# A change to a kernel

A Trainium2 kernel in raw Bass. Each change is traced through the code before it is run; then its result is given, and at the end why.

## The kernel

This version passes the check below. Parts that the changes do not touch are left out, as marked.

~~~python
from contextlib import ExitStack
import numpy as np
# ... lines 3 to 8 stand in the diff
P = 128
IMGS, TOKS, D = 32, 324, 256
PATCHES, TEXT = 196, 128
KC = 768 // P
DC = D // P
HALF = PATCHES // 2
NSTATE = 16
# ... lines 16 to 18 left out
class Stage:
# ... lines 20 to 26 left out
    def sb(self, name, shape, dt=F32):
        return self.ctx.enter_context(self.nc.sbuf_tensor(f"{self.tag}_{name}", shape, dt))
    def ps(self, name, shape):
        return self.ctx.enter_context(self.nc.psum_tensor(f"{self.tag}_{name}", shape, F32))
    def sem(self, name):
        return self.ctx.enter_context(self.nc.semaphore(f"{self.tag}_{name}"))
    def block(self):
        return self.ctx.enter_context(self.nc.Block())
def taps_stage(nc, T, kpad):
    with Stage(nc, "taps") as s:
        par = s.sb("par", [P, 4, DC, NSTATE])
        om = s.sb("om", [P, DC, 1])
        sg = s.sb("sg", [P, 2, DC, NSTATE])
# ... lines 40 to 46 left out
        def _(sp):
# ... lines 48 to 56 left out
        def _(act):
            act.wait_ge(loaded, 80)
            act.activation(sg[:], par[:, 0:2], ACT.Tanh, scale=0.5).then_inc(tanhs, 1)
        @block.vector
        def _(dve):
# ... lines 62 to 85 left out
def embed_stage(nc, T, h0, xn_t):
    with Stage(nc, "emb") as s:
        w1 = s.sb("w1", [P, KC, D])
        w2 = s.sb("w2", [P, DC, D])
# ... lines 90 to 95 left out
        ht = s.sb("ht", [P, 3, D])
        st, mv = s.sb("st", [P, 3, 6]), s.sb("mv", [P, 3, 2])
# ... lines 98 to 100 left out
        ln = s.sb("ln", [P, 6, 3])
        xn = s.sb("xn", [P, 3, D])
# ... lines 103 to 106 left out
        (weights, patches_in, text_in, hid_done, hid_silu, emb_done, ht_ready, init, stats, aggr, rstd, pool_step,
         normed, tr_done, xnt_ready, h0_out, xnt_out) = [s.sem(n) for n in (
# ... lines 109 to 115 left out
        def _(sp):
            for dst, src in ((w1[:], T["tok_W1"].rearrange("(k p) n -> p k n", p=P)),
# ... lines 118 to 123 left out
                sp.dma_start(dst, src).then_inc(weights, 16)
            sp.wait_ge(init, 4)
            with sp.Fori(0, IMGS) as i:
# ... lines 127 to 130 left out
                sp.dma_start(ht[:, 2, :], T["txt"][i]).then_inc(text_in, 16)
# ... lines 132 to 134 left out
        def _(pe):
# ... lines 136 to 152 left out
            def turn(n):
                pe.wait_ge(normed, 3 * n)
                pe.wait_ge(xnt_ready, 2 * n - 2)
# ... lines 156 to 170 left out
        def _(act):
            act.sem_inc(hid_silu, 2)
            act.sem_inc(xnt_ready, 2)
# ... lines 174 to 176 left out
            def silu(i):
                act.wait_ge(hid_done, i + 2)
                act.wait_ge(emb_done, i + 1)
                for f in range(DC):
                    act.activation(g[:, f, :], hid[:, f, :], ACT.Silu, bias=b1[:, f:f + 1]).then_inc(hid_silu, 1)
            def store_rows(i):
                act.wait_ge(ht_ready, i + 2)
                act.wait_ge(text_in, 16 * i + 16)
                act.dma_start(h0[i, 0:PATCHES, :].rearrange("(j p) d -> p j d", j=2),
                              ht[0:HALF, 0:2, :]).then_inc(h0_out, 16)
                act.dma_start(h0[i, PATCHES:TOKS, :], ht[:, 2, :]).then_inc(h0_out, 16)
            def affine(n):
                act.wait_ge(tr_done, n)
                act.wait_ge(xnt_out, 16 * n - 16)
                for c in range(DC):
                    act.activation(xnt[:, c, :], tr[c][:, 0:TOKS], ACT.Identity, bias=lnb[:, c:c + 1],
                                   scale=lnw[:, c:c + 1]).then_inc(xnt_ready, 1)
                act.wait_ge(xnt_ready, 2 * n)
# ... lines 195 to 205 left out
        def _(dve):
            dve.memset(ht[:], 0.0).then_inc(init, 1)
            dve.memset(neg[:], -0.5).then_inc(init, 1)
            dve.memset(eps[:], EPS).then_inc(init, 1)
            dve.sem_inc(init, 1)
# ... lines 211 to 213 left out
            dve.wait_ge(init, 4)
            with dve.Fori(0, IMGS) as i:
# ... lines 216 to 222 left out
                for j in range(3):
                    dve.bn_stats(st[:, j, :], ht[:, j, :]).then_inc(stats, 1)
# ... lines 225 to 227 left out
                for j in range(3):
                    dve.bn_aggr(mv[:, j, :], st[:, j, :]).then_inc(aggr, 1)
                dve.wait_ge(rstd, i + 2)
                dve.wait_ge(tr_done, i + 1)
                for j in range(3):
                    dve.tensor_scalar(xn[:, j, :], ht[:, j, :], mv[:, j, 0:1], ln[:, 5, j:j + 1],
                                      ALU.subtract, ALU.mult).then_inc(normed, 1)
        @block.gpsimd
        def _(pool):
# ... lines 237 to 240 left out
            pool.wait_ge(init, 4)
            with pool.Fori(0, IMGS) as i:
                pool.wait_ge(aggr, 3 * i + 3)
                pool.wait_ge(normed, 3 * i + 3)
                norm_chain(pool, mv, neg, eps, ln, pool_step, 6 * i).then_inc(rstd, 1)
def norm_chain(pool, mv, neg, eps, ln, step, base):
    var = mv[:, :, 1]
    pool.tensor_tensor(ln[:, 0, :], var, eps[:], ALU.add).then_inc(step, 1)
    pool.wait_ge(step, base + 1)
    pool.tensor_tensor(ln[:, 1, :], ln[:, 0, :], neg[:], ALU.pow).then_inc(step, 1)
    pool.wait_ge(step, base + 2)
    pool.tensor_tensor(ln[:, 2, :], ln[:, 1, :], ln[:, 1, :], ALU.mult).then_inc(step, 1)
    pool.wait_ge(step, base + 3)
    pool.tensor_tensor(ln[:, 3, :], ln[:, 2, :], var, ALU.mult).then_inc(step, 1)
    pool.wait_ge(step, base + 4)
    pool.tensor_tensor(ln[:, 3, :], ln[:, 3, :], eps[:], ALU.add).then_inc(step, 1)
    pool.wait_ge(step, base + 5)
    pool.tensor_tensor(ln[:, 4, :], ln[:, 3, :], neg[:], ALU.pow).then_inc(step, 1)
    pool.wait_ge(step, base + 6)
    return pool.tensor_tensor(ln[:, 5, :], ln[:, 4, :], ln[:, 1, :], ALU.mult)
def ema_stage(nc, T, kpad, xn_t, mx):
    QD = 4
    GQ = GROUPS // QD
    with Stage(nc, "ema") as s:
# ... lines 265 to 274 left out
        def _(sp):
# ... lines 276 to 286 left out
        def _(pool):
            pool.memset(toep[:], 0.0).then_inc(cleared, 1)
        @block.scalar
        def _(act):
# ... lines 291 to 295 left out
            for n, (dh, bc, k) in enumerate(work):
# ... lines 297 to 300 left out
                act.activation(o[:, t % 2].rearrange("p t (k d) -> p k d t", k=8)[:, k],
                               banks[n % 4][0:TC].rearrange("p g (j t) -> p (g j) t", j=4), ACT.Silu).then_inc(silu_done, 1)
        @block.tensor
        def _(pe):
            pe.wait_ge(toep_in, 64)
            for n, (dh, bc, k) in enumerate(work):
# ... lines 307 to 319 left out
EXPERTS = 8
MU, SIGMA = 0.707107, 0.282095
ERF_SCALE = 1.0 / (SIGMA * 2.0 ** 0.5)
COLS = 12
GRP = TOKS // COLS
N = COLS * IMGS
class Chain:
    def __init__(self, eng, sem, base):
        self.eng, self.sem, self.at = eng, sem, base
# ... lines 329 to 332 left out
def mix_stage(nc, T, h0, mx, h2):
    with Stage(nc, "mix") as s:
# ... lines 335 to 342 left out
        rot = s.sb("rot", [P, 4])
        trig = s.sb("trig", [P, 2, IMGS])
# ... lines 345 to 354 stand in the diff
        ebase = s.sb("ebase", [P, 3 * EXPERTS])
        ht, mt = s.sb("ht", [P, 3, D]), s.sb("mt", [P, 3, D])
        st, mv, ln = s.sb("st", [P, 3, 6]), s.sb("mv", [P, 3, 2]), s.sb("ln", [P, 6, 3])
        x1, xn, hx = s.sb("x1", [P, 3, D]), s.sb("xn", [P, 3, D]), s.sb("hx", [P, 3, D])
        mxt, xnt = s.sb("mxt", [P, DC, N]), s.sb("xnt", [P, DC, N])
        zt, rt = s.sb("zt", [P, N]), s.sb("rt", [P, 4, N])
        qt, kt = s.sb("qt", [P, N]), s.sb("kt", [P, N])
# ... lines 362 to 364 left out
        hrt = s.sb("hrt", [P, 4, N])
# ... lines 366 to 369 left out
        xft = s.sb("xft", [P, DC, N])
        lg = s.sb("lg", [P, 3, EXPERTS + 1])
        rs = s.sb("rs", [P, 3, 3])
        ex = s.sb("ex", [P, 2, 3, EXPERTS])
        pr = s.sb("pr", [P, 3, EXPERTS])
        cmp = s.sb("cmp", [P, 2, 3, EXPERTS * EXPERTS])
# ... lines 376 to 383 stand in the diff
        down = s.ps("down", [P, 2, 512])
        names = ("weights init rot_step bias_done ht_in mt_in stats aggr rstd pool_step x1_ready xn_ready hx_ready "
# ... lines 386 to 397 stand in the diff
        loads = [(ident[:], T["ident"]), (lnw[:], T["ln_w"]), (lnb[:], T["ln_b"]),
                 (wv[:], T["wv"].rearrange("(c p) n -> p c n", p=P)),
                 (wzr[:], T["wzr"].rearrange("(c p) n -> p c n", p=P)),
                 (wuh[:], T["wuh"].rearrange("(c p) n -> p c n", p=P)),
# ... lines 402 to 418 stand in the diff
                    sp.dma_start(ht[IMGS * b:IMGS * (b + 1)],
                                 h0.rearrange("t (g j b) d -> g b t j d", j=3, b=4)[n, b]
# ... lines 421 to 424 left out
            sp.wait_ge(h2_out, 64 * GRP + 64)
        @block.tensor
        def _(pe):
            pe.wait_ge(weights, LOADED)
            def turn_in(n):
                pe.wait_ge(mt_in, 16 * n + 16)
                pe.wait_ge(xft_ready, 2 * n + 2)
                pe.wait_ge(hr_ready, 3 * n + 3)
                pe.wait_ge(route_step, NROUTE * n + 1)
                for c in range(DC):
                    for j in range(3):
                        mm = pe.transpose(bank[c][:, j * P:(j + 1) * P], mt[:, j, c * P:(c + 1) * P], ident[:])
                mm.then_inc(mt_turned, 1)
                pe.wait_ge(xn_ready, 3 * n + 3)
                pe.wait_ge(pre_ready, 3 * n + 3)
                for c in range(DC):
                    for j in range(3):
                        mm = pe.transpose(bank[2 + c][:, j * P:(j + 1) * P], xn[:, j, c * P:(c + 1) * P], ident[:])
                mm.then_inc(xn_turned, 1)
            def z_r(n, q):
                if q == 0:
                    pe.wait_ge(mxt_ready, 2 * n + 4)
                if q == 2:
                    pe.wait_ge(xnt_ready, 2 * n + 4)
                if q == 4:
                    pe.wait_ge(zr_silu, 5 * n + 1)
                for c in range(DC):
                    mm = pe.matmul(bank[q % 4][:, 0:N], wzr[:, c, q * P:(q + 1) * P], mxt[:, c, :],
                                   start=c == 0, stop=c == DC - 1)
                mm.then_inc(zr_done, 1)
            def scores(n):
                pe.wait_ge(qk_ready, 2 * n + 4)
                pe.wait_ge(zr_silu, 5 * n + 2)
                for j in range(3):
                    for b in range(4):
                        o = j * P + b * IMGS
                        mm = pe.matmul(bank[1][b * IMGS:(b + 1) * IMGS, j * IMGS:(j + 1) * IMGS],
                                       kt[:, o:o + IMGS], qt[:, o:o + IMGS], start=True, stop=True)
                mm.then_inc(sc_done, 1)
            def values(n):
                pe.wait_ge(zr_silu, 5 * n + 5)
                for j, k in enumerate((0, 2, 3)):
                    for c in range(DC):
                        mm = pe.matmul(bank[k][:, :], xnt[:, c, j * P:(j + 1) * P], wv[:, c, :],
                                       start=c == 0, stop=c == DC - 1)
                    mm.then_inc(v_done, 1)
            def attend(n):
                pe.wait_ge(at_ready, 4 * n + 4)
                pe.wait_ge(v_ready, 3 * n + 6)
                for j, k in enumerate((1, 0, 2)):
                    for f in range(4):
                        mm = pe.matmul(bank[k][:, f * P:(f + 1) * P], v[:, j, f * P:(f + 1) * P], at[:, j, :],
                                       start=True, stop=True)
                    mm.then_inc(av_done, 1)
            def update(n):
                for j, k in enumerate((3, 1, 0)):
                    pe.wait_ge(hr_ready, 3 * n + 6)
                    for c in range(DC):
                        pe.matmul(bank[k][:, :], mxt[:, c, j * P:(j + 1) * P], wuh[:, c, :], start=c == 0, stop=False,
                                  skip_group_check=True)
                    for f in range(4):
                        mm = pe.matmul(bank[k][:, D:], hrt[:, f, j * P:(j + 1) * P], wh[:, f, :],
                                       start=False, stop=f == 3, skip_group_check=True)
                    mm.then_inc(uh_done, 1)
            def turn_out(n):
                pe.wait_ge(xf_ready, 3 * n + 3)
                pe.wait_ge(pre_ready, 3 * n + 6)
                for c, k in enumerate((0, 2)):
# ... lines 493 to 495 left out
            def router(n):
                pe.wait_ge(xft_ready, 2 * n + 4)
                for j in range(3):
                    for c in range(DC):
                        mm = pe.matmul(bank[1][:, 16 * j:16 * j + EXPERTS + 1], xft[:, c, j * P:(j + 1) * P],
                                       wr[:, c, :], start=c == 0, stop=c == DC - 1)
                mm.then_inc(rt_done, 1)
# ... lines 503 to 528 stand in the diff
                for q in range(5):
                    z_r(n, q)
                scores(n)
                values(n)
                attend(n)
# ... lines 534 to 558 stand in the diff
            pe.matmul(bank[0][:, 0:IMGS], rotb[:, :, :].rearrange("p a b -> p (a b)"), rotated[:, 0, :],
                      start=True, stop=True).then_inc(bias_done, 1)
            pe.wait_ge(init, INIT)
            attention(0)
            router(0)
            with pe.Fori(0, GRP - 1) as m:
                body(m, m + 1)
# ... lines 566 to 571 stand in the diff
                act.wait_ge(mt_turned, n + 2)
                act.wait_ge(uh_done, 3 * n + 3)
                for c in range(DC):
                    act.activation(mxt[:, c, :], bank[c][:, 0:N], ACT.Copy).then_inc(mxt_ready, 1)
                act.wait_ge(xn_turned, n + 2)
                act.wait_ge(v_done, 3 * n + 3)
                for c in range(DC):
                    act.activation(xnt[:, c, :], bank[2 + c][:, 0:N], ACT.Identity, bias=lnb[:, c:c + 1],
                                   scale=lnw[:, c:c + 1]).then_inc(xnt_ready, 1)
            def evac_zr(n, q):
# ... lines 582 to 584 left out
                if q == 1:
                    act.wait_ge(hr_ready, 3 * n + 3)
                act.activation(zt[:] if q == 0 else rt[:, q - 1, :], bank[q % 4][:, 0:N], ACT.Silu,
                               bias=bzr[:, q:q + 1]).then_inc(zr_silu, 1)
            def silu_v(n):
                act.wait_ge(av_done, 3 * n + 3)
                for j in range(3):
                    act.wait_ge(vb_ready, 3 * n + j + 1)
                    act.activation(v[:, j, :], v[:, j, :], ACT.Silu).then_inc(v_ready, 1)
            def act_uh(n):
                for j in range(3):
                    act.wait_ge(pre_ready, 3 * n + j + 4)
                    act.activation(uh[:, j, 0:D], uh[:, j, 0:D], ACT.Tanh, scale=0.5).then_inc(uh_act, 1)
                    act.activation(uh[:, j, D:], uh[:, j, D:], ACT.Silu).then_inc(uh_act, 1)
            def evac_out(n):
# ... lines 600 to 605 stand in the diff
                act.activation(gate[:], lg[:, :, EXPERTS:], ACT.Tanh,
# ... lines 607 to 615 stand in the diff
                    act.dma_start(h2.rearrange("t (g j b) d -> g b t j d", j=3, b=4)[m, b],
                                  acc[IMGS * b:IMGS * (b + 1)]).then_inc(h2_out, 16)
            def attention(n):
                evac_in(n)
                for q in range(5):
                    evac_zr(n, q)
                silu_v(n)
                act_uh(n)
                evac_out(n)
# ... lines 625 to 645 stand in the diff
            attention(0)
            with act.Fori(0, GRP - 1) as m:
                body(m, m + 1)
            for e in range(9):
                silu_e(GRP - 1, e)
            store(GRP - 1)
# ... lines 652 to 661 stand in the diff
            pool.memset(eps[:], EPS).then_inc(init, 1)
            pool.memset(ebase[:], float(np.float32(np.e))).then_inc(init, 1)
            pool.memset(at[:], 0.0).then_inc(init, 1)
            pool.sem_inc(init, 1)
            pool.wait_ge(init, INIT)
            def rsqrt1(n):
                pool.wait_ge(aggr, 3 * n + 3)
                pool.wait_ge(hx_ready, n + 1)
# ... lines 670 to 678 stand in the diff
                pool.tensor_tensor(ln2[:, 1, :], ln2[:, 0, :], neg[:], ALU.pow).then_inc(rstd2, 1)
            def exps(n):
                pool.wait_ge(route_step, NROUTE * n + 4)
                pool.tensor_tensor(ex[:, 1].rearrange("p j e -> p (j e)"), ebase[:],
# ... lines 683 to 695 stand in the diff
            one(dve.scalar_tensor_tensor(rotated[:, 0, :], trig[:, 0, :], rot[:, 0:1], rotated[:, 1, :],
                                         ALU.mult, ALU.add))
            one(dve.tensor_scalar(rotated[:, 1, :], trig[:, 1, :], rot[:, 3:4], None, ALU.mult))
            one(dve.scalar_tensor_tensor(rotated[:, 2, :], trig[:, 0, :], rot[:, 2:3], rotated[:, 1, :],
                                         ALU.mult, ALU.add))
            one(dve.tensor_copy(rotb[:], rotated[:, 2:3, :].broadcast_to([P, 4, IMGS])))
            one(dve.tensor_tensor(buh[:, D:], buh[:, D:], bh[:], ALU.add))
            dve.wait_ge(bias_done, 1)
            dve.tensor_scalar(biasc[:, 0, :], bank[0][:, 0:IMGS], ERF_SCALE, -MU * ERF_SCALE,
# ... lines 705 to 711 stand in the diff
                dve.wait_ge(rstd, n + 1)
                dve.wait_ge(stats, 3 * n + 3)
# ... lines 714 to 728 stand in the diff
                dve.wait_ge(zr_silu, 5 * n + 1)
                dve.wait_ge(sc_done, n + 1)
                dve.tensor_scalar(qt[:], zt[:], qk[:, 0:1], qk[:, 2:3], ALU.mult, ALU.add).then_inc(qk_ready, 1)
                dve.tensor_scalar(kt[:], zt[:], qk[:, 1:2], qk[:, 3:4], ALU.mult, ALU.add).then_inc(qk_ready, 1)
            def erf(n):
# ... lines 734 to 751 left out
                dve.wait_ge(av_done, 3 * n + 3)
# ... lines 753 to 757 left out
            def bias_v(n):
                dve.wait_ge(av_done, 3 * n + 3)
                for j, k in enumerate((0, 2, 3)):
                    dve.wait_ge(v_done, 3 * n + j + 4)
                    dve.tensor_tensor(v[:, j, :], bank[k][:, :], bv[:], ALU.add).then_inc(vb_ready, 1)
            def times_r(n):
                dve.wait_ge(uh_done, 3 * n + 3)
                for j, k in enumerate((1, 0, 2)):
                    dve.wait_ge(av_done, 3 * n + j + 4)
                    dve.tensor_tensor(hrt[:, :, j * P:(j + 1) * P], bank[k][:, :].rearrange("p (f l) -> p f l", f=4),
                                      rt[:, :, j * P:(j + 1) * P], ALU.mult).then_inc(hr_ready, 1)
            def bias_uh(n):
                dve.wait_ge(h1_ready, n + 1)
                for j, k in enumerate((3, 1, 0)):
                    dve.wait_ge(uh_done, 3 * n + j + 4)
                    dve.tensor_tensor(uh[:, j, :], bank[k][:, :], buh[:], ALU.add).then_inc(pre_ready, 1)
            def combine(n):
                dve.wait_ge(uh_act, 6 * n + 12)
                dve.wait_ge(sum_done, 27 * n + 3)
                u, c = uh[:, :, 0:D], uh[:, :, D:]
                step = Chain(dve, comb_step, 2 * n)
# ... lines 779 to 785 stand in the diff
                dve.wait_ge(stats2, 3 * n + 3)
# ... lines 787 to 792 stand in the diff
                    dve.tensor_scalar(xf[:, j, :], h1[:, j, :], mv2[:, j, 0:1], ln2[:, 1, j:j + 1],
                                      ALU.subtract, ALU.mult).then_inc(xf_ready, 1)
            def route(n):
                dve.wait_ge(rt_done, n + 1)
                step = Chain(dve, route_step, NROUTE * n + 1)
                E3 = [P, 3, EXPERTS]
                dve.wait_ge(gate_tanh, n + 1)
                step(dve.tensor_copy(lg[:], bank[1][:, 0:48].rearrange("p (j x) -> p j x", j=3)[:, :, 0:EXPERTS + 1]))
                step(dve.tensor_reduce(rs[:, 0, :], lg[:, :, 0:EXPERTS], AX.X, ALU.max))
                step(dve.tensor_tensor(ex[:, 0], lg[:, :, 0:EXPERTS], rs[:, 0, :].unsqueeze(2).broadcast_to(E3), ALU.subtract))
                dve.wait_ge(exp_done, n + 2)
# ... lines 804 to 806 left out
                EE = [P, 3, EXPERTS, EXPERTS]
                other = pr[:].unsqueeze(2).broadcast_to(EE)
                own = pr[:].unsqueeze(3).broadcast_to(EE)
                gt, eq = (cmp[:, k].rearrange("p j (a b) -> p j a b", a=EXPERTS) for k in range(2))
                dve.tensor_tensor(gt, other, own, ALU.is_gt)
                step(dve.tensor_tensor(eq, other, own, ALU.is_equal))
                step(dve.tensor_tensor(cmp[:, 1], cmp[:, 1], lower[:].broadcast_to([P, 3, EXPERTS * EXPERTS]), ALU.mult))
                step(dve.tensor_tensor(cmp[:, 0], cmp[:, 0], cmp[:, 1], ALU.add))
                step(dve.tensor_reduce(rank[:], gt, AX.X, ALU.add))
                dve.wait_ge(sum_done, 27 * n + 27)
                step(dve.scalar_tensor_tensor(comb[:, :, 0:EXPERTS], rank[:], 1.5, pr[:], ALU.is_lt, ALU.mult))
                dve.wait_ge(gate_tanh, n + 2)
                dve.tensor_scalar(comb[:, :, EXPERTS:], gate[:], 0.5, 0.5, ALU.mult, ALU.add).then_inc(comb_ready, 1)
            def add_expert(m, e):
                dve.wait_ge(down_done, 9 * m + e + 2)
                if e == 0:
                    dve.wait_ge(comb_ready, m + 2)
                    dve.wait_ge(h2_out, 64 * m + 64)
                else:
                    dve.wait_ge(sum_done, 27 * m + 3 * e + 27)
                for j in range(3):
                    dve.scalar_tensor_tensor(acc[:, j, :], down[:, j // 2, (j % 2) * D:(j % 2 + 1) * D],
                                             comb[:, j, e:e + 1], (h1 if e == 0 else acc)[:, j, :],
                                             ALU.mult, ALU.add).then_inc(sum_done, 1)
# ... lines 831 to 870 stand in the diff
HEADS, HD, R = 8, 64, 32
INNER = HEADS * HD
# ... lines 873 to 876 left out
SPAN = sum(WIDTHS)
TURN = 6.283185
ROUND = 1.5 * 2.0 ** 23
PREP = "tA0 tA1 gates ang x0 x1 x2 dd Csh Bsh d0 d1 d2 d3 lt Ga Gb C B z0 z1 z2".split()
AHEAD = ((2,), (3,), (4, 5), (6,), (7,), (), (), (), ())
TAIL = "og0 og1 og2 og3 wo0 wo1 wo2 xe0 xe1 re0 re1 re2".split()
# ... lines 883 to 885 left out
        self.sem, self.per = stage.sem(name), per
# ... lines 887 to 889 left out
    def before(self, n, k=None):
# ... lines 891 to 900 left out
def scan_stage(nc, T, h2, lam_d, out):
    with Stage(nc, "scan") as s:
# ... lines 903 to 915 left out
        ht, res = s.sb("ht", [TC, 3, D]), s.sb("res", [TC, 3, D])
        st, mv, ln = s.sb("st", [TC, 3, 6]), s.sb("mv", [TC, 3, 2]), s.sb("ln", [TC, 2, 3])
        xn, xnt = s.sb("xn", [TC, 3, D]), s.sb("xnt", [P, DC, TOKS])
# ... lines 919 to 958 left out
        weights, init, ffs = s.sem("weights"), s.sem("init"), s.sem("ffs")
        block = s.block()
        INIT = 7
# ... lines 962 to 965 left out
        def before(eng, name, n, k=None):
# ... lines 967 to 971 left out
        def was_read(eng, ring, n, name):
            _, _, read, k = ring.at(name)
            eng.wait_ge(read.sem, read.now(n, k))
        def read_before(eng, ring, n, name):
            _, _, read, k = ring.at(name)
            eng.wait_ge(read.sem, read.before(n, k))
        def used_before(eng, ring, n, name):
            _, full, _, k = ring.at(name)
# ... lines 980 to 1002 left out
        def _(sp):
            for dst, src in loads:
                sp.dma_start(dst, src).then_inc(weights, 16)
            def load(n):
                before(sp, "xn_ready", n)
                sp.dma_start(ht[:], h2[n].rearrange("(j p) d -> p j d", p=TC)).then_inc(S["ht_in"].sem, 16)
# ... lines 1009 to 1027 left out
            def body(n, i, t, f):
                if t is not None:
                    load_res(t)
                if n is not None:
                    load(n)
                if f is not None:
                    store(f)
                if n is not None:
                    shift(n)
                    spread(n)
            sp.wait_ge(init, INIT)
# ... lines 1039 to 1041 left out
        def _(pe):
            pe.wait_ge(weights, LOADED)
            pe.wait_ge(init, INIT)
            pe.wait_ge(ffs, 5)
            def fill(ring, n, name, matmuls, after=()):
                bank, full, read, k = ring.at(name)
                latest = {read: k - 1}
                for piece in after:
                    _, _, other, m = ring.at(piece)
# ... lines 1051 to 1108 left out
            def scores(i, h):
                if h == 0:
                    was_read(pe, prep, i, "C")
                    was_read(pe, prep, i, "B")
                wait(pe, "a_done", 8 * i + 8 + h)
                r = slice(64 * (h % 2), 64 * (h % 2) + 64)
                for j in range(3):
                    o = 0 if j < 2 else WIDTHS[1]
                    mm = pe.matmul(rot[0:TC, min(j, 1), o:o + WIDTHS[j]], kr[r, h // 2, j * TC:(j + 1) * TC],
                                   qr[r, h // 2, j * TC:], start=True, stop=True)
                mm.then_inc(S["rot_done"].sem, 1)
# ... lines 1120 to 1158 left out
            def body(n, i, t, f):
# ... lines 1160 to 1219 left out
        def _(act):
            act.wait_ge(ffs, 4)
            act.activation(ff[:, 0], ff[:, 2], ACT.Sin, scale=TURN).then_inc(ffs, 1)
            act.wait_ge(init, INIT)
            def copy_turned(n, c):
                bank, read = filled(act, prep, n, f"tA{c}")
                act.activation(xnt[:, c, :], bank[:, 0:TOKS], ACT.Copy).then_inc(read, 1)
# ... lines 1227 to 1241 left out
            def copy_x(n, j):
# ... lines 1243 to 1247 left out
                act.activation(x[:, j, :], bank[0:TC, :], ACT.Copy).then_inc(read, 1)
            def copy_shared(n, name, dst):
                bank, read = filled(act, prep, n, name)
                act.activation(dst[:], bank[0:NSH, 0:TOKS], ACT.Copy).then_inc(read, 1)
            def copy_g(n, name, o, w):
                bank, read = filled(act, prep, n, name)
                before(act, "a_done", n)
                act.activation(gsh[:, o:o + w], bank[0:TC, 0:w], ACT.Copy).then_inc(read, 1)
# ... lines 1256 to 1261 left out
            def silu_z(n, j):
                before(act, "og_ready", n, j + 1)
                bank, read = filled(act, prep, n, f"z{j}")
                act.activation(zs[:, j, :], bank[0:TC, :], ACT.Silu).then_inc(read, 1)
# ... lines 1266 to 1274 left out
            def copy_tail(t, name, dst):
                bank, read = filled(act, tail, t, name)
                act.activation(dst, bank[:, 0:TOKS], ACT.Copy).then_inc(read, 1)
# ... lines 1278 to 1285 left out
            def body(n, i, t, f):
# ... lines 1287 to 1337 left out
        def _(pool):
            for sig in Signal.every:
                pool.sem_inc(sig.sem, sig.per)
            pool.memset(neg[:], -0.5).then_inc(init, 1)
            pool.memset(eps[:], EPS).then_inc(init, 1)
            pool.memset(ones[:], 1.0).then_inc(init, 1)
            pool.memset(xs[:], 0.0).then_inc(init, 1)
            pool.sem_inc(init, 1)
            pool.wait_ge(init, INIT)
# ... lines 1347 to 1373 left out
            def body(n, i, t, f):
                if n is not None:
                    rsqrt(n, "aggr", "xn_ready", mv, ln, "rs_step", "rstd")
                if t is not None:
                    rsqrt(t, "aggr2", "xe_ready", mv2, ln2, "rs_step2", "rstd2")
                if n is not None:
                    beta_x(n)
                    gamma_x(n)
                    d_x(n)
            run(pool, body)
        @block.vector
        def _(dve):
# ... lines 1386 to 1392 left out
            dve.sem_inc(init, 2)
            dve.wait_ge(init, INIT)
            def stats_of(n, src, st_, mv_, stats, aggr, rstd):
                before(dve, rstd, n)
                for j in range(3):
                    dve.bn_stats(st_[:, j, :], src[:, j, :]).then_inc(S[stats].sem, 1)
# ... lines 1399 to 1402 left out
            def norm(n, src, dst, mv_, ln_, rstd, ready):
                now(dve, rstd, n)
                for j in range(3):
                    dve.tensor_scalar(dst[:, j, :], src[:, j, :], mv_[:, j, 0:1], ln_[:, 1, j:j + 1],
                                      ALU.subtract, ALU.mult).then_inc(S[ready].sem, 1)
            def gates(n):
                before(dve, "al_exp", n)
                before(dve, "gate_tanh", n)
                bank, _ = filled(dve, prep, n, "gates")
                step = Chain(dve, S["g_step"].sem, NG * n + NG)
                gv = bank[0:TC, 0:72].rearrange("p (j g) -> p j g", g=24)
                _, _, read, _ = prep.at("gates")
# ... lines 1415 to 1419 left out
            def softplus(n):
                a, _, w, b, r, s_, s2, p = (gx[:, k] for k in range(8))
# ... lines 1422 to 1453 left out
            def angle(n, q):
# ... lines 1455 to 1459 left out
                bank, _ = filled(dve, prep, n, f"d{q}")
# ... lines 1461 to 1465 left out
            def reduce_angles(n):
                now(dve, "turns", n)
                dve.tensor_scalar(th[:, 1], th[:, 0], ROUND, ROUND, ALU.add, ALU.subtract).then_inc(S["r_step"].sem, 1)
                now(dve, "r_step", n)
                dve.tensor_tensor(th[:, 2], th[:, 0], th[:, 1], ALU.subtract).then_inc(S["angles"].sem, 1)
            def copy_lam(n):
                bank, _ = filled(dve, prep, n, "lt")
# ... lines 1473 to 1520 left out
            def residual(t, j):
# ... lines 1522 to 1524 left out
                bank, _ = filled(dve, tail, t, f"wo{j}")
# ... lines 1526 to 1536 left out
            def body(n, i, t, f):
# ... lines 1538 to 1610 left out
    T = {"patches": x.transpose(0, 2, 1, 3).reshape(IMGS, P, KC * PATCHES), "txt": a["txt"],
         "tok_W1": a["L0_tok_W1"], "tok_b1": cols(a["L0_tok_b1"]), "tok_W2": a["L0_tok_W2"], "tok_b2": a["L0_tok_b2"],
         "delta": a["L0_attn_ema_delta"][:, :, 0], "alpha": a["L0_attn_ema_alpha"][:, :, 0],
         "beta": a["L0_attn_ema_beta"][:, :, 0], "gamma": a["L0_attn_ema_gamma"], "omega": cols(a["L0_attn_ema_omega"]),
         "ln_w": cols(a["L0_attn_ln_w"]), "ln_b": cols(a["L0_attn_ln_b"]), "ident": np.eye(P, dtype=np.float32)}
# ... lines 1616 to 1655 left out
    T = {k: nc.dram_tensor(f"in_{k}", v.shape, mybir.dt.from_np(v.dtype), kind="ExternalInput").ap()
         for k, v in arrays.items()}
# ... lines 1658 to 1661 left out
~~~

## The check

Each version is built for the chip and then run in the instruction-level simulator with its race detector on. The run must end, and the outputs must be finite and agree with the reference within bounds. A version can fail by a data race, a semaphore race, a deadlock, NaN or inf, wrong values, a read of memory that it has not written, or a refusal by the build. The simulator fills memory that was never written with NaN and refuses most reads of bytes that still belong to an earlier tile.

## Change 1, to the kernel above

~~~diff
--- before.py
+++ after.py
@@ -3,6 +3,7 @@
 import concourse.bass as bass
 from concourse import mybir
 F32 = mybir.dt.float32
+F32R = mybir.dt.float32r
 ALU = mybir.AluOpType
 ACT = mybir.ActivationFunctionType
 AX = mybir.AxisListType
@@ -345,10 +346,9 @@
         rotated = s.sb("rotated", [P, 3, IMGS])
         rotb = s.sb("rotb", [P, 4, IMGS])
         biasc = s.sb("biasc", [P, 1, IMGS])
-        w1 = s.sb("w1", [P, EXPERTS, DC, D])
-        w2 = s.sb("w2", [P, EXPERTS, DC, D])
-        wgu = s.sb("wgu", [P, DC, 2 * D])
-        wsd = s.sb("wsd", [P, DC, D])
+        w1 = s.sb("w1", [P, 2, EXPERTS + 2, DC, D], F32R)
+        w2 = s.sb("w2", [P, 2, EXPERTS + 1, DC, D], F32R)
+        raw = s.sb("raw", [P, 2, 2, DC, D])
         wr = s.sb("wr", [P, DC, EXPERTS + 1])
         lower = s.sb("lower", [P, 1, EXPERTS * EXPERTS])
         neg, eps, hold = s.sb("neg", [P, 3]), s.sb("eps", [P, 3]), s.sb("hold", [P, 1])
@@ -376,8 +376,10 @@
         rank = s.sb("rank", [P, 3, EXPERTS])
         gate = s.sb("gate", [P, 3, 1])
         comb = s.sb("comb", [P, 3, EXPERTS + 1])
+        xfr = s.sb("xfr", [P, 2, DC, N], F32R)
         he = s.sb("he", [P, DC, N])
-        sg, hs = s.sb("sg", [P, DC, N]), s.sb("hs", [P, DC, N])
+        her = s.sb("her", [P, 2, 2, DC, N], F32R)
+        sg = s.sb("sg", [P, DC, N])
         acc = s.sb("acc", [P, 3, D])
         bank = [s.ps(f"bank{k}", [P, 512]) for k in range(4)]
         up = s.ps("up", [P, DC, 512])
@@ -386,12 +388,12 @@
                  "mt_turned xn_turned mxt_ready xnt_ready zr_done zr_silu qk_ready sc_done erf_step at_ready v_done "
                  "vb_ready v_ready av_done hr_ready uh_done pre_ready uh_act comb_step h1_ready stats2 aggr2 rstd2 "
                  "pool_step2 xf_ready xft_done xft_ready rt_done gate_tanh route_step exp_done comb_ready up_done "
-                 "eh_silu sh_mult down_done sum_done h2_out").split()
+                 "eh_silu sh_mult down_done sum_done h2_out raw_in raw_high raw_used xft_high xft_low he_high he_low sh_high").split()
         (weights, init, rot_step, bias_done, ht_in, mt_in, stats, aggr, rstd, pool_step, x1_ready, xn_ready, hx_ready,
          mt_turned, xn_turned, mxt_ready, xnt_ready, zr_done, zr_silu, qk_ready, sc_done, erf_step, at_ready, v_done,
          vb_ready, v_ready, av_done, hr_ready, uh_done, pre_ready, uh_act, comb_step, h1_ready, stats2, aggr2, rstd2,
          pool_step2, xf_ready, xft_done, xft_ready, rt_done, gate_tanh, route_step, exp_done, comb_ready, up_done,
-         eh_silu, sh_mult, down_done, sum_done, h2_out) = [s.sem(x) for x in names]
+         eh_silu, sh_mult, down_done, sum_done, h2_out, raw_in, raw_high, raw_used, xft_high, xft_low, he_high, he_low, sh_high) = [s.sem(x) for x in names]
         block = s.block()
         NERF, NROUTE = 16, 11
         INIT = 7
@@ -402,17 +404,24 @@
                  (wh[:], T["wh"].rearrange("(c p) n -> p c n", p=P)),
                  (bv[:], T["bv"].broadcast_to([P, 512])), (buh[:], T["buh"].broadcast_to([P, 512])),
                  (bh[:], T["bh"].broadcast_to([P, D])), (bzr[:], T["bzr"]), (qk[:], T["qk"]), (rot[:], T["rot"]),
-                 (trig[:], T["trig"]), (w1[:], T["w1"].rearrange("e (c p) n -> p e c n", p=P)),
-                 (w2[:], T["w2"].rearrange("e (c p) n -> p e c n", p=P)),
-                 (wgu[:], T["wgu"].rearrange("(c p) n -> p c n", p=P)),
-                 (wsd[:], T["wsd"].rearrange("(c p) n -> p c n", p=P)),
+                 (trig[:], T["trig"]),
                  (wr[:], T["wr"].rearrange("(c p) n -> p c n", p=P)),
                  (lower[:, 0, :], T["lower"].broadcast_to([P, EXPERTS * EXPERTS]))]
         LOADED = 16 * len(loads)
+        pairs = [(w, e, 2, T[name][e:e + 2].rearrange("e (c p) n -> p e c n", p=P))
+                 for w, name in ((w1, "w1"), (w2, "w2")) for e in range(0, EXPERTS, 2)]
+        pairs += [(w1, EXPERTS, 2, T["wgu"].rearrange("(c p) (e n) -> p e c n", p=P, e=2)),
+                  (w2, EXPERTS, 1, T["wsd"].rearrange("(c p) (e n) -> p e c n", p=P, e=1))]
+        PARTS = ((1, 0), (0, 1), (0, 0))
         @block.sync
         def _(sp):
             for dst, src in loads:
                 sp.dma_start(dst, src).then_inc(weights, 16)
+            for k, (_, _, count, src) in enumerate(pairs):
+                if k >= 2:
+                    sp.wait_ge(raw_used, k - 1)
+                for e in range(count):
+                    sp.dma_start(raw[:, k % 2, e], src[:, e]).then_inc(raw_in, 16)
             with sp.Fori(0, GRP) as n:
                 sp.wait_ge(hx_ready, n + 1)
                 for b in range(4):
@@ -503,26 +512,24 @@
             def up_proj(m, e):
                 if e == 0:
                     pe.wait_ge(sh_mult, m + 1)
-                    pe.wait_ge(xft_ready, 2 * m + 4)
+                    pe.wait_ge(xft_low, m + 2)
                 else:
                     pe.wait_ge(eh_silu, 9 * m + e)
                 for f in range(DC):
                     for c in range(DC):
-                        w = w1[:, e, c, f * P:(f + 1) * P] if e < EXPERTS else \
-                            wgu[:, c, (e - EXPERTS) * D + f * P:(e - EXPERTS) * D + (f + 1) * P]
-                        mm = pe.matmul(up[:, f, 0:N], w, xft[:, c, :], start=c == 0, stop=c == DC - 1)
+                        for a, b in PARTS:
+                            mm = pe.matmul(up[:, f, 0:N], w1[:, a, e, c, f * P:(f + 1) * P], xfr[:, b, c, :],
+                                           start=(a, c) == (1, 0), stop=(a, b, c) == (0, 0, DC - 1))
                 mm.then_inc(up_done, 1)
             def down_proj(m, e):
-                if e < EXPERTS:
-                    pe.wait_ge(eh_silu, 9 * m + e + 1)
-                else:
-                    pe.wait_ge(sh_mult, m + 2)
+                pe.wait_ge(he_low, 9 * m + e + 2)
                 pe.wait_ge(sum_done, 27 * m + 3 * e + 27)
-                src, w = (he, w2[:, e]) if e < EXPERTS else (hs, wsd)
                 for j in range(3):
                     for f in range(DC):
-                        mm = pe.matmul(down[:, j // 2, (j % 2) * D:(j % 2 + 1) * D], src[:, f, j * P:(j + 1) * P],
-                                       w[:, f, :], start=f == 0, stop=f == DC - 1)
+                        for a, b in PARTS:
+                            mm = pe.matmul(down[:, j // 2, (j % 2) * D:(j % 2 + 1) * D],
+                                           her[:, e % 2, b, f, j * P:(j + 1) * P], w2[:, a, e, f, :],
+                                           start=(a, f) == (1, 0), stop=(a, b, f) == (0, 0, DC - 1))
                 mm.then_inc(down_done, 1)
             def attention(n):
                 turn_in(n)
@@ -534,25 +541,21 @@
                 update(n)
                 turn_out(n)
             def body(m, n):
-                def both(e, *between):
-                    up_proj(m, e)
-                    if n is not None:
-                        for f in between:
-                            f()
+                between = {}
+                if n is not None:
+                    between = {0: (lambda: turn_in(n),), 1: (lambda: z_r(n, 0), lambda: z_r(n, 1), lambda: z_r(n, 2)),
+                               2: (lambda: z_r(n, 3), lambda: z_r(n, 4), lambda: scores(n)), 3: (lambda: values(n),),
+                               4: (lambda: attend(n),), 5: (lambda: update(n),)}
+                up_proj(m, 0)
+                for e in range(EXPERTS):
+                    for part in between.get(e, ()):
+                        part()
+                    up_proj(m, e + 1)
                     down_proj(m, e)
-                both(0)
-                both(1, lambda: turn_in(n))
-                both(2, lambda: z_r(n, 0), lambda: z_r(n, 1), lambda: z_r(n, 2))
-                both(3, lambda: z_r(n, 3), lambda: z_r(n, 4), lambda: scores(n))
-                both(4, lambda: values(n))
-                both(5, lambda: attend(n))
-                both(6, lambda: update(n))
-                both(7)
-                up_proj(m, 8)
-                up_proj(m, 9)
+                up_proj(m, EXPERTS + 1)
                 if n is not None:
                     turn_out(n)
-                down_proj(m, 8)
+                down_proj(m, EXPERTS)
                 if n is not None:
                     router(n)
             pe.wait_ge(rot_step, 6)
@@ -566,6 +569,9 @@
             body(GRP - 1, None)
         @block.scalar
         def _(act):
+            for k, (w, e, count, _) in enumerate(pairs):
+                act.wait_ge(raw_in, 16 * sum(p[2] for p in pairs[:k + 1]))
+                act.activation(w[:, 0, e:e + count], raw[:, k % 2, 0:count], ACT.Copy).then_inc(raw_high, 1)
             act.wait_ge(weights, LOADED)
             act.wait_ge(init, INIT)
             def evac_in(n):
@@ -600,6 +606,8 @@
                 act.wait_ge(xft_done, n + 2)
                 for c, k in enumerate((0, 2)):
                     act.activation(xft[:, c, :], bank[k][:, 0:N], ACT.Copy).then_inc(xft_ready, 1)
+                act.wait_ge(xft_ready, 2 * n + 4)
+                act.activation(xfr[:, 0], xft[:], ACT.Copy).then_inc(xft_high, 1)
             def tanh_gate(n):
                 act.wait_ge(route_step, NROUTE * n + 2)
                 act.wait_ge(comb_ready, n + 1)
@@ -607,9 +615,15 @@
                                scale=0.5).then_inc(gate_tanh, 1)
             def silu_e(m, e):
                 act.wait_ge(up_done, 10 * m + e + 1)
-                if e < EXPERTS:
-                    act.wait_ge(down_done, 9 * m + e + 1)
-                act.activation((he if e < EXPERTS else sg)[:], up[:, :, 0:N], ACT.Silu).then_inc(eh_silu, 1)
+                if e == EXPERTS:
+                    act.wait_ge(sh_mult, m + 1)
+                    act.activation(sg[:], up[:, :, 0:N], ACT.Silu).then_inc(eh_silu, 1)
+                    return
+                act.wait_ge(he_low, 9 * m + e + 1)
+                act.activation(he[:], up[:, :, 0:N], ACT.Silu).then_inc(eh_silu, 1)
+                act.wait_ge(eh_silu, 9 * m + e + 1)
+                act.wait_ge(down_done, 9 * m + (2, 1)[e] if e < 2 else 9 * m + e + 1)
+                act.activation(her[:, e % 2, 0], he[:], ACT.Copy).then_inc(he_high, 1)
             def store(m):
                 act.wait_ge(sum_done, 27 * m + 54)
                 for b in range(4):
@@ -625,21 +639,20 @@
                 tanh_gate(n)
             def body(m, n):
                 silu_e(m, 0)
+                evac_in(n)
                 silu_e(m, 1)
-                evac_in(n)
-                silu_e(m, 2)
                 for q in range(3):
                     evac_zr(n, q)
-                silu_e(m, 3)
+                silu_e(m, 2)
                 for q in range(3, 5):
                     evac_zr(n, q)
+                silu_e(m, 3)
+                silu_v(n)
                 silu_e(m, 4)
-                silu_v(n)
                 silu_e(m, 5)
-                silu_e(m, 6)
                 act_uh(n)
-                silu_e(m, 7)
-                silu_e(m, 8)
+                for e in range(6, EXPERTS + 1):
+                    silu_e(m, e)
                 evac_out(n)
                 tanh_gate(n)
                 store(m)
@@ -652,10 +665,10 @@
         @block.gpsimd
         def _(pool):
             for sem, credit in ((hx_ready, 1), (mt_turned, 1), (xn_turned, 1), (uh_done, 3), (v_done, 3), (qk_ready, 2),
-                                (hr_ready, 3), (av_done, 3), (comb_ready, 1), (down_done, 1), (h1_ready, 1),
+                                (hr_ready, 3), (av_done, 3), (comb_ready, 1), (down_done, 2), (he_low, 1), (xft_low, 1), (h1_ready, 1),
                                 (xft_done, 1), (rstd, 1), (rstd2, 1), (xft_ready, 2), (pre_ready, 3), (gate_tanh, 1),
                                 (route_step, 1), (sc_done, 1), (v_ready, 3), (uh_act, 6), (sum_done, 27), (sh_mult, 1),
-                                (h2_out, 64), (xn_ready, 0), (mxt_ready, 2), (xnt_ready, 2), (exp_done, 1)):
+                                (h2_out, 64), (mxt_ready, 2), (xnt_ready, 2), (exp_done, 1)):
                 if credit:
                     pool.sem_inc(sem, credit)
             pool.memset(neg[:], -0.5).then_inc(init, 1)
@@ -670,9 +683,7 @@
                 norm_chain(pool, mv, neg, eps, ln, pool_step, 6 * n).then_inc(rstd, 1)
             def rsqrt2(n):
                 pool.wait_ge(aggr2, 3 * n + 3)
-                if isinstance(n, int):
-                    pool.wait_ge(init, INIT)
-                else:
+                if not isinstance(n, int) or n > 0:
                     pool.wait_ge(xf_ready, 3 * n)
                 pool.tensor_tensor(ln2[:, 0, :], mv2[:, :, 1], eps[:], ALU.add).then_inc(pool_step2, 1)
                 pool.wait_ge(pool_step2, n + 1)
@@ -683,13 +694,20 @@
                                    ex[:, 0].rearrange("p j e -> p (j e)"), ALU.pow).then_inc(exp_done, 1)
             rsqrt1(0)
             rsqrt2(0)
+            rsqrt1(1)
             exps(0)
-            with pool.Fori(1, GRP) as n:
-                rsqrt1(n)
+            with pool.Fori(1, GRP - 1) as n:
                 rsqrt2(n)
+                rsqrt1(n + 1)
                 exps(n)
+            rsqrt2(GRP - 1)
+            exps(GRP - 1)
         @block.vector
         def _(dve):
+            for k, (w, e, count, _) in enumerate(pairs):
+                dve.wait_ge(raw_high, k + 1)
+                dve.tensor_tensor(w[:, 1, e:e + count], raw[:, k % 2, 0:count], w[:, 0, e:e + count], ALU.subtract
+                                  ).then_inc(raw_used, 1)
             dve.wait_ge(weights, LOADED)
             one = Chain(dve, rot_step, 0)
             one(dve.tensor_scalar(rotated[:, 1, :], trig[:, 1, :], rot[:, 1:2], None, ALU.mult))
@@ -705,7 +723,7 @@
                               ALU.mult, ALU.add).then_inc(init, 1)
             dve.sem_inc(init, 1)
             dve.wait_ge(init, INIT)
-            def norm_in(n):
+            def stats_in(n):
                 dve.wait_ge(ht_in, 64 * n + 64)
                 for j in range(3):
                     dve.bn_stats(st[:, j, :], ht[:, j, :]).then_inc(stats, 1)
@@ -714,15 +732,17 @@
                 dve.memset(hold[:], 0.0)
                 for j in range(3):
                     dve.bn_aggr(mv[:, j, :], st[:, j, :]).then_inc(aggr, 1)
+            def norm_twice(n):
                 dve.wait_ge(rstd, n + 2)
+                dve.wait_ge(xn_turned, n + 1)
+                for j in range(3):
+                    dve.tensor_scalar(xn[:, j, :], ht[:, j, :], mv[:, j, 0:1], ln[:, 5, j:j + 1],
+                                      ALU.subtract, ALU.mult).then_inc(xn_ready, 1)
+            def norm_once(n):
                 dve.wait_ge(h1_ready, n + 1)
                 for j in range(3):
                     dve.tensor_scalar(x1[:, j, :], ht[:, j, :], mv[:, j, 0:1], ln[:, 1, j:j + 1],
                                       ALU.subtract, ALU.mult).then_inc(x1_ready, 1)
-                dve.wait_ge(xn_turned, n + 1)
-                for j in range(3):
-                    dve.tensor_scalar(xn[:, j, :], ht[:, j, :], mv[:, j, 0:1], ln[:, 5, j:j + 1],
-                                      ALU.subtract, ALU.mult).then_inc(xn_ready, 1)
                 dve.wait_ge(x1_ready, 3 * n + 3)
                 dve.tensor_tensor(hx[:], ht[:], x1[:], ALU.add).then_inc(hx_ready, 1)
             def make_qk(n):
@@ -779,7 +799,7 @@
                 step(dve.tensor_tensor(c, c, x1[:], ALU.subtract))
                 step(dve.scalar_tensor_tensor(c, u, 1.0, c, ALU.add, ALU.mult))
                 dve.scalar_tensor_tensor(h1[:], c, 0.5, hx[:], ALU.mult, ALU.add).then_inc(h1_ready, 1)
-            def norm_out(n):
+            def stats_out(n):
                 dve.wait_ge(h1_ready, n + 2)
                 for j in range(3):
                     dve.bn_stats(st2[:, j, :], h1[:, j, :]).then_inc(stats2, 1)
@@ -787,6 +807,7 @@
                 dve.memset(hold[:], 0.0)
                 for j in range(3):
                     dve.bn_aggr(mv2[:, j, :], st2[:, j, :]).then_inc(aggr2, 1)
+            def norm_out(n):
                 dve.wait_ge(rstd2, n + 2)
                 dve.wait_ge(xft_done, n + 1)
                 for j in range(3):
@@ -831,40 +852,73 @@
             def gate_shared(m):
                 dve.wait_ge(up_done, 10 * m + 10)
                 dve.wait_ge(eh_silu, 9 * m + 9)
-                dve.tensor_tensor(hs[:], sg[:], up[:, :, 0:N], ALU.mult).then_inc(sh_mult, 1)
+                dve.wait_ge(he_low, 9 * m + 9)
+                dve.tensor_tensor(he[:], sg[:], up[:, :, 0:N], ALU.mult).then_inc(sh_mult, 1)
+                dve.wait_ge(sh_mult, m + 2)
+                dve.wait_ge(down_done, 9 * m + 9)
+                dve.tensor_copy(her[:, 0, 0], he[:]).then_inc(sh_high, 1)
+                dve.wait_ge(sh_high, m + 1)
+                dve.tensor_tensor(her[:, 0, 1], he[:], her[:, 0, 0], ALU.subtract).then_inc(he_low, 1)
+            def low_e(m, e):
+                dve.wait_ge(he_high, 8 * m + e + 1)
+                dve.tensor_tensor(her[:, e % 2, 1], he[:], her[:, e % 2, 0], ALU.subtract).then_inc(he_low, 1)
+            def low_xft(n):
+                dve.wait_ge(xft_high, n + 1)
+                dve.tensor_tensor(xfr[:, 1], xft[:], xfr[:, 0], ALU.subtract).then_inc(xft_low, 1)
             def attention(n):
-                norm_in(n)
+                stats_in(n)
+                norm_twice(n)
+                norm_once(n)
                 make_qk(n)
                 erf(n)
                 bias_v(n)
                 times_r(n)
                 bias_uh(n)
                 combine(n)
+                stats_out(n)
                 norm_out(n)
+                stats_in(n + 1)
+                low_xft(n)
                 route(n)
-            def body(m, n):
-                norm_in(n)
-                for e in range(3):
-                    add_expert(m, e)
+            def body(m, n, after):
+                norm_twice(n)
+                low_e(m, 0)
+                norm_once(n)
+                low_e(m, 1)
+                add_expert(m, 0)
                 make_qk(n)
-                add_expert(m, 3)
+                low_e(m, 2)
+                add_expert(m, 1)
+                low_e(m, 3)
+                add_expert(m, 2)
                 erf(n)
                 bias_v(n)
+                low_e(m, 4)
+                add_expert(m, 3)
+                times_r(n)
+                low_e(m, 5)
                 add_expert(m, 4)
-                times_r(n)
+                bias_uh(n)
+                low_e(m, 6)
                 add_expert(m, 5)
-                bias_uh(n)
+                low_e(m, 7)
+                combine(n)
                 add_expert(m, 6)
-                combine(n)
+                stats_out(n)
                 norm_out(n)
                 add_expert(m, 7)
                 gate_shared(m)
+                if after is not None:
+                    stats_in(after)
                 add_expert(m, 8)
+                low_xft(n)
                 route(n)
             attention(0)
-            with dve.Fori(0, GRP - 1) as m:
-                body(m, m + 1)
+            with dve.Fori(0, GRP - 2) as m:
+                body(m, m + 1, m + 2)
+            body(GRP - 2, GRP - 1, None)
             for e in range(EXPERTS):
+                low_e(GRP - 1, e)
                 add_expert(GRP - 1, e)
             gate_shared(GRP - 1)
             add_expert(GRP - 1, EXPERTS)
~~~

### Trace

1. Hunks in diff order.
 - `F32R` added.
 - `w1`, `w2` become F32R high/low pairs, and `raw` is staging. `wgu`, `wsd` fold into them.
 - `xfr`, `her` added; `hs` dropped.
 - Eight semaphores: `raw_in raw_high raw_used xft_high xft_low he_high he_low sh_high`.
 - `loads` shortened; `pairs` streamed by sp through two `raw` slots.
 - PE: three products per term in `up`, `down`; new waits; `up_proj(m, e + 1)` issued ahead of `down_proj(m, e)`.
 - ACT: high copies, `silu_e` rewritten, body reordered.
 - Pool: `down_done` credit goes 1 to 2; `he_low`, `xft_low` get 1; `rsqrt1` runs one turn ahead.
 - DVE: low parts, `norm_in`/`norm_out` split, body reordered.

2. Space. Per partition `w1` is 2*10*2*256*4 = 40960 bytes, `w2` 36864, `raw` 8192: 86016 against the former 38912. `xfr` adds 6144, `her` 12288, and `hs` gives back 3072. Growth is 62464 bytes. Several mix-stage buffers are declared on left-out lines, so no exact total can be formed. The visible ones, with likely shapes for the rest, come to roughly 200 KiB against about 208 usable. No refusal follows from that.

3. Operands. Do both sides of each new matmul carry F32R? `w1` with `xfr`, and `her` with `w2`: yes, and each is written by ACT or DVE into an F32R tile, while the DMA lands in F32 `raw`. The output is 384 or 256 fp32 columns, within one 512-column bank. In `up_proj` the start is (a,c)=(1,0), the first matmul only, and the stop is the last. In `down_proj` j=0 and j=1 share a bank, but j=0's group is finished before j=1's start clears the bits, and its data stays. Closed.

4. Weight staging. sp issues k=0 (two DMAs) and k=1 (two) without a wait; k=2 waits `raw_used` 1. ACT at k=0 waits `raw_in` 32, at k=1 64; the last, k=9, waits 16*19 = 304. Can increments of k=1 fill the 32? The Trainium skill's DMA page says that two DMAs in flight sharing a semaphore can do exactly that on silicon, since engines finish independently. All four sit on one sp queue. Whether the check orders increments of one queue is not shown. This stays a possible fault, not one certain from the code. Slot reuse closes: the DVE subtraction that posts `raw_used` follows ACT's read through `raw_high`.

5. Who writes `w1` before PE reads it? ACT writes the high part, DVE waits `raw_high` and writes the low, then much later posts `xft_low`. PE's first `up_proj` waits `xft_low` 2, which is credit 1 plus `low_xft(0)`. Closed. `up_proj(m, e)` waits `eh_silu` 9m+e, so the former `up` contents have been read. At e=0, `sh_mult` m+1 covers the shared product. Closed.

6. `her` slots under the new `down_done` credit of 2. The count after expert e of turn m is 9m+e+3.
 - e=0 waits 9m+2: expert 8 of turn m-1, the last user of slot 0, gives 9(m-1)+11 = 9m+2. Right.
 - e=1 waits 9m+1: expert 7 gives 9m+1. Right.
 - e=2 waits 9m+3: expert 0 gives 9m+3. Right.
 - `gate_shared` waits 9m+9: expert 6 gives 9m+9. Right.
 All these constants assume the credit of 2. `he` is held by `he_low` 9m+e+1, right with credit 1.

7. The other consumer of `down_done` is `add_expert`, which no hunk alters: `dve.wait_ge(down_done, 9 * m + e + 2)`. Under the old credit 1, expert e finishing gave 9m+e+2, exact. Under credit 2 it gives 9m+e+3. For m=0, e=0 the wait is 2, met by the credit alone. For m=0, e=4 it is 6, met when expert 3 finishes. For e=8 it is 10, met by expert 7. The wait is one `down_proj` early on every trip.

8. Does another wait order `add_expert(m, e)` behind `down_proj(m, e)`? At e=0: `comb_ready` m+2 comes from `route`, and `h2_out` 64m+64 from the prior store. At e>0: `sum_done` comes from DVE itself. In the DVE body, `low_e(m, 1)` precedes `add_expert(m, 0)`. It needs `he_high` 8m+2, so ACT's `silu_e(m, 1)`, so `up_done` of `up_proj(m, 1)`, which PE issues before `down_proj(m, 0)`. `silu_e(m, 1)` asks only `down_done` 9m+1. Nothing in that chain requires `down_proj(m, 0)`. A middle trip: `add_expert(m, 3)` follows `low_e(m, 4)`, whose copy waits 9m+5, i.e. expert 2 finished. Still one short.

9. The last turn is tighter: `low_e(GRP - 1, e)` is directly followed by `add_expert(GRP - 1, e)`, while PE's `down_proj` needs that same `he_low` to begin. DVE then reads `down[:, j // 2, ...]` as PE writes those two banks. The PSUM page gives no arbitration: TensorE writing and VectorE reading one bank and quadrant raises a collision.

10. Could PE's side close it? `down_proj(m, e)` waits `sum_done` 27m+3e+27, which covers the sums through expert e-1 only. So expert e's write and expert e's read are unordered both ways.

11. Remaining DVE order. `stats_in(n + 1)` overwrites `mv` and `st` after `norm_once(n)`, whose wait on `x1_ready` 3n+3 covers the earlier DVE reads of both. `rsqrt1(n + 1)` waits `hx_ready` n+2, met by credit 1 plus `hx` of turns 0..n, so `ln` row 1 has been read. `ht` is reloaded after `hx_ready`. No cycle shows: ACT's `evac_in` between `silu_e` 0 and 1 matches PE's `turn_in` before `up_proj` 1.

12. Weighing. The early `add_expert` wait is certain from printed lines on every expert: a read of `down` that nothing orders after the matmuls filling it. Early reads could also see stale or unwritten PSUM, but the unordered access should be met first. The shared `raw_in` count comes earlier in the program but depends on how one queue's DMAs are ordered. The forecast is a data race on `down`.

Verdict before the run: it fails with a data race (chance of passing: 4 in 100).

### Result

The version failed with a semaphore race.

~~~text
SemaphoreRace: Activation (I-1865) waits for semaphore $182 mix_raw_in >= 32, which can be met by SP (I-881) (incremented it to 16), SP (I-882) (incremented it to 32) and also by SP (I-883) (incremented it to 48), SP (I-884) (incremented it to 64): on hardware the wait may pass after either.
~~~

## Trying a fix

Steps 4 and 7. Step 4's shared count is the message: ACT's wait for mix_raw_in >= 32 needs SP I-881 and I-882, but I-883 and I-884, already in flight for k=1, can fill it. One semaphore per raw slot cures this. Step 7's early down_done wait needs 9m+e+3.

~~~diff
--- before.py
+++ after.py
@@ -389,10 +389,10 @@
                  "vb_ready v_ready av_done hr_ready uh_done pre_ready uh_act comb_step h1_ready stats2 aggr2 rstd2 "
                  "pool_step2 xf_ready xft_done xft_ready rt_done gate_tanh route_step exp_done comb_ready up_done "
-                 "eh_silu sh_mult down_done sum_done h2_out raw_in raw_high raw_used xft_high xft_low he_high he_low sh_high").split()
+                 "eh_silu sh_mult down_done sum_done h2_out raw_in raw_high raw_used xft_high xft_low he_high he_low sh_high raw_odd").split()
         (weights, init, rot_step, bias_done, ht_in, mt_in, stats, aggr, rstd, pool_step, x1_ready, xn_ready, hx_ready,
          mt_turned, xn_turned, mxt_ready, xnt_ready, zr_done, zr_silu, qk_ready, sc_done, erf_step, at_ready, v_done,
          vb_ready, v_ready, av_done, hr_ready, uh_done, pre_ready, uh_act, comb_step, h1_ready, stats2, aggr2, rstd2,
          pool_step2, xf_ready, xft_done, xft_ready, rt_done, gate_tanh, route_step, exp_done, comb_ready, up_done,
-         eh_silu, sh_mult, down_done, sum_done, h2_out, raw_in, raw_high, raw_used, xft_high, xft_low, he_high, he_low, sh_high) = [s.sem(x) for x in names]
+         eh_silu, sh_mult, down_done, sum_done, h2_out, raw_in, raw_high, raw_used, xft_high, xft_low, he_high, he_low, sh_high, raw_odd) = [s.sem(x) for x in names]
         block = s.block()
         NERF, NROUTE = 16, 11
@@ -422,5 +422,5 @@
                     sp.wait_ge(raw_used, k - 1)
                 for e in range(count):
-                    sp.dma_start(raw[:, k % 2, e], src[:, e]).then_inc(raw_in, 16)
+                    sp.dma_start(raw[:, k % 2, e], src[:, e]).then_inc(raw_odd if k % 2 else raw_in, 16)
             with sp.Fori(0, GRP) as n:
                 sp.wait_ge(hx_ready, n + 1)
@@ -571,5 +571,5 @@
         def _(act):
             for k, (w, e, count, _) in enumerate(pairs):
-                act.wait_ge(raw_in, 16 * sum(p[2] for p in pairs[:k + 1]))
+                act.wait_ge(raw_odd if k % 2 else raw_in, 16 * sum(p[2] for p in pairs[k % 2:k + 1:2]))
                 act.activation(w[:, 0, e:e + count], raw[:, k % 2, 0:count], ACT.Copy).then_inc(raw_high, 1)
             act.wait_ge(weights, LOADED)
@@ -840,5 +840,5 @@
                 dve.tensor_scalar(comb[:, :, EXPERTS:], gate[:], 0.5, 0.5, ALU.mult, ALU.add).then_inc(comb_ready, 1)
             def add_expert(m, e):
-                dve.wait_ge(down_done, 9 * m + e + 2)
+                dve.wait_ge(down_done, 9 * m + e + 3)
                 if e == 0:
                     dve.wait_ge(comb_ready, m + 2)
~~~

Each slot's next DMAs follow raw_used, hence ACT's wait on the previous fill. The counts end at 160 for even k and 144 for odd k. The exact down_done count puts every read of down behind its matmuls. It adds no cycle in the printed order, since down_proj(m, e) needs only low_e(m, e) and the sums before e. One semaphore more should fit. A numeric or ordering fault in left-out lines remains possible. Chance of passing: 84 in 100.

The patched version passed the check.

The run confirms that the patched version passes in the simulator; it was not run on a chip. The patch cures the shared count and gives up no overlap of the two slots. The `down_done` hunk was not run alone. The forecast's "needs only" is false: `down_proj(m, e)` stands behind `up_proj(m, e + 1)` and the parts between, and at e=8 its `he_low` comes from `gate_shared`.

## Why change 1 failed

The deciding rule is on the Trainium skill's DMA page: completion is not FIFO per issuing engine, so a wait for some of the DMAs in flight on one semaphore can be filled by the others. The page asks for one semaphore per slot in flight.

A chip could be harmed too: the page reports stale reads from such sharing, and ACT could copy unlanded `raw` into `w1`. In the first kernel the weight loads shared `weights`, but every printed wait on it asks for the full `LOADED`.

The trace in hindsight. Step 4 found the place and the page's rule, then let it go: "Whether the check orders increments of one queue is not shown". The page's rule gives one sp queue no such order, and the check lists semaphore races. Step 12 then ranked the fault as merely possible, though the unordered increments are there on every run and come first in the program.

The fault of steps 7 to 10 looks real by the count. The failing run stopped earlier, so a race on `down` was never shown, and the patched version, which waits `9 * m + e + 3`, does not test it alone. In the first kernel credit 1 made the old wait exact.

Step 2's "roughly 200 KiB" rested on shapes not printed and proved nothing; its growth of 62464 bytes recounts correctly.

To carry over. For each wait on a semaphore that several DMAs increment, list the increments that the wait does not count. Each must be ordered after the wait or after the increments that the wait counts; issue from one queue gives neither order.
